# A change to a kernel

A Trainium2 kernel in raw Bass. Each change is traced through the code before it is run; then its result is given, and at the end why.

## The inputs

From the reference program:

~~~python
kernel_name = 'mk_gnn_resnorm_d4_gnn_r32_ae50f5'
~~~

The reference program's inputs, by name, type and shape:

~~~text
x: float32 [3125, 128]
src: int32 [100000]
dst: int32 [100000]
edge_type_500: int32 [100000]
L0_gnn_rel_emb: float32 [500, 128]
L0_gnn_W_neighbor: float32 [128, 128]
L0_gnn_loop_weight: float32 [128, 128]
L1_gnn_query_kernel: float32 [128, 128]
L1_gnn_query_bias: float32 [128]
L1_gnn_key_kernel: float32 [128, 128]
L1_gnn_key_bias: float32 [128]
L1_gnn_kernel: float32 [128, 128]
L1_gnn_bias: float32 [128]
L2_gnn_weight: float32 [128, 128]
L3_gnn_W1: float32 [128, 128]
L3_gnn_b1: float32 [128]
L3_gnn_W2: float32 [128, 128]
L3_gnn_b2: float32 [128]
~~~

## The kernel

This version passes the check below. Parts that the changes do not touch are left out, as marked.

~~~python
import concourse.bass as bass
from concourse import mybir
from contextlib import ExitStack
F32, BF16, F16, I32 = mybir.dt.float32, mybir.dt.bfloat16, mybir.dt.float16, mybir.dt.int32
ALU = mybir.AluOpType
ACT = mybir.ActivationFunctionType
AX = mybir.AxisListType
ds = bass.ds
N = 3125
E = 100000
D = 128
P = 128
NREL = 500
SB = -(-N // P)
TB = -(-NREL // P)
CW = 448
NC = -(-N // CW)
NP = NC * CW
EPS = 1e-5
RB = 112
RPC = CW // RB
NRB = NP // RB
W = 12
ND = SB * P
# ... lines 25 to 29 left out
T = 4
# ... lines 31 to 33 left out
WG = 32
NTG = -(-E // (P * G))
QJ = 9
QP = NTG * G // QJ
# ... lines 38 to 45 left out
class Steps:
    def __init__(self, eng, sem, base=0):
        self.eng, self.sem, self.base, self.n = eng, sem, base, 0
    def done(self, ins):
        self.n += 1
        ins.then_inc(self.sem, 1)
    def done_here(self):
        self.n += 1
        self.eng.sem_inc(self.sem, 1)
    def wait(self):
        self.eng.wait_ge(self.sem, self.base + self.n)
    def link(self, ins):
        self.done(ins)
        self.wait()
# ... lines 60 to 64 left out
def allocate(nc, ctx):
    m = Mem()
    sb = lambda name, shape, dt: ctx.enter_context(nc.sbuf_tensor(name, shape, dt))
    m.ident = sb("ident", [P, P], F32)
    m.identb = sb("identb", [P, P], BF16)
    m.eps = sb("eps", [P, RPC], F32)
    m.passed = ctx.enter_context(nc.semaphore("passed"))
    m.minus_half = sb("minus_half", [P, NRB], F32)
    m.ps = ctx.enter_context(nc.psum_tensor("ps", [P, 8, 512], F32))
# ... lines 74 to 79 stand in the diff
        def room(n):
            at[0] += n
            return flat[:, at[0] - n:at[0]]
# ... lines 83 to 85 left out
        low = carve(2, I32)
# ... lines 87 to 92 left out
        row = room(NT)[0:1, :]
        here, ahead, top, width, jump, inside = (room(QJ)[0:QP, :] for _ in range(6))
# ... lines 95 to 114 stand in the diff
        ORDER = (4, 2, 5, 3, 6, 0, 1)
        def load(eng, k, a):
            eng.dma_start(raw[:, k, 0:NG - 1, :],
                          a[0:G6].rearrange("(g p e) -> p g e", g=NG - 1, e=P)).then_inc(loaded[k], 16)
            eng.dma_start(raw[0:r, k, NG - 1, :],
                          a[G6:TF * P].rearrange("(p e) -> p e", e=P)).then_inc(loaded[k], 16)
            eng.dma_start(raw[r:r + 1, k, NG - 1, 0:TR], a[TF * P:E].rearrange("(p e) -> p e", p=1))\
               .then_inc(loaded[k], 16)
# ... lines 123 to 128 left out
        def _(sp):
            load(sp, 0, dst)
            last = dst[E - 1:E].rearrange("(p q e) -> p q e", p=1, q=1)
            with nc.allow_non_contiguous_dma(reason="the last node fills up the last tiles"):
                sp.dma_start(raw[r:r + 1, 0, NG - 1, TR:P].unsqueeze(2), last.to_broadcast([1, P - TR, 1]),
                             allow_slow_non_contiguous=True).then_inc(loaded[0], 16)
                sp.dma_start(raw[r + 1:TG, 0, NG - 1, :].unsqueeze(2), last.to_broadcast([TG - r - 1, P, 1]),
                             allow_slow_non_contiguous=True).then_inc(loaded[0], 16)
            load(sp, 2, typ)
            fill(sp, 2, typ)
            sp.wait_ge(ends_copied, 1)
            sp.dma_start(ends_d.rearrange("k (g p) -> g k p", p=TG), ends_t.rearrange("g (k p) -> g k p", k=2))\
              .then_inc(based, 16)
            sp.wait_ge(based, 16)
            sp.dma_start(row, ends_d[0:1, :]).then_inc(baseb, 16)
            for k, lo, v in ((0, 0, here), (0, 1, ahead), (1, 0, top)):
                sp.dma_start(v, ends_d[k, lo:lo + QP * QJ].rearrange("(p j) -> p j", j=QJ)).then_inc(baseb, 16)
        @block.gpsimd
        def _(pool):
            pool.memset(m.ident[:, :], 0.0).then_inc(zeroed, 1)
            pool.memset(m.identb[:, :], 0.0).then_inc(zeroed, 1)
            pool.wait_ge(zeroed, 2)
            pool.affine_select(out=m.ident[:, :], in_=m.ident[:, :], compare_op=ALU.not_equal, fill=1.0,
                               base=0, pattern=[[-1, P]], channel_multiplier=1).then_inc(idr, 1)
            pool.iota(t.iota[:, :, :], [[1, W * SB], [0, T]], base=0, channel_multiplier=0,
                      allow_small_or_imprecise_dtypes=True)
            pool.memset(m.minus_half[:, :], -0.5)
            pool.memset(m.eps[:, :], EPS)
            pool.affine_select(out=m.identb[:, :], in_=m.identb[:, :], compare_op=ALU.not_equal, fill=1.0,
                               base=0, pattern=[[-1, P]], channel_multiplier=1)
            for h in range(NH - 1):
                pool.memset(t.hot[h][:, :].bitcast(F32), 0.0)
        @block.vector
        def _(v):
# ... lines 163 to 221 left out
        def _(act):
            load(act, 1, src)
            fill(act, 1, src)
            for j in range(14):
                k, h = ORDER[j // 2], j % 2
                n = 4 * TG if h == 0 else 3 * TG
                act.wait_ge(turned, j + 1)
                nc.scalar.activation(t.key[k][:, h * 4 * TG:h * 4 * TG + n], m.bank[j % 6][:, 0:n], ACT.Copy)\
                  .then_inc(copied, 1)
        @block.tensor
        def _(pe):
# ... lines 233 to 238 left out
            for j in range(14):
                k, h = ORDER[j // 2], j % 2
                pe.wait_ge(ready, j // 2 + 1)
                if j >= 6:
                    pe.wait_ge(copied, j - 5)
                for g in range(4 if h == 0 else 3):
                    last = nc.tensor.transpose(m.bank[j % 6][:, g * TG:(g + 1) * TG], fl[:, k, 4 * h + g, :],
                                               m.ident[0:TG, 0:TG])
# ... lines 247 to 252 stand in the diff
        hot = t.hot + [t.spare]
        hot_src = [q[:, 0:T * WG * SB].rearrange("p (b d u) -> p b d u", d=WG, u=T) for q in hot]
        hot_typ = [q[:, T * WG * SB:T * WG * (SB + TB)].rearrange("p (b d u) -> p b d u", d=WG, u=T) for q in hot]
        hot_row = [q[:, T * WG * (SB + TB):HOT].rearrange("p (k n u) -> p k n u", k=2, u=T) for q in hot]
        unread = hot[0][:, 0:T * WG * (SB + TB)].rearrange("p (b d u) -> p b d u", d=WG, u=T)
        shared = [unread[:, :, W + h, 1:2] for h in range(NSH)]
        names = "cleared vacant col_ready mm_done evac bank_free added any_keys any_hot any_used any_copied".split()
        cleared, vacant, col_ready, mm_done, evac, bank_free, added, any_keys, any_hot, any_used, any_copied = \
            (ctx.enter_context(nc.semaphore(n)) for n in names)
        block = ctx.enter_context(nc.Block())
        NW = -(-N // W)
        SA = 512 // WG
        def group_window(s):
            return m.ps[:, 2 * s:2 * s + 2, :].rearrange("p k n -> p (k n)")[:, 0:WG * (SB + TB)]\
                .rearrange("p (b d) -> p b d", d=WG)
        @block.vector
        def _(v):
            v.sem_inc(any_copied, 1)
            def clear_ends():
                v.memset(m.counts[:, :, 0:EDGE], 0.0).then_inc(cleared, 1)
                v.memset(m.counts[:, :, ND - P:ND], 0.0).then_inc(cleared, 1)
            def one_hots(r, h):
                keys = lambda k, n: t.key[k][:, ds(T * r, T)].unsqueeze(1).unsqueeze(1).to_broadcast([P, n, W, T])
# ... lines 276 to 281 left out
            def make(r, h):
                v.wait_ge(mm_done, T * r - T * NH + T)
                one_hots(r, h).then_inc(col_ready, 1)
# ... lines 285 to 301 left out
            with v.Else():
                FAR = 10000.0
# ... lines 304 to 327 left out
        def _(pool):
            bad = pool.value_load(t.bad[0:1, 0:1], min_val=0, max_val=1)
            with pool.If(bad == 0):
                def adds(i, n):
                    base = nc.values_load_multi_w_load_instructions(
                        t.gbase[0:1, ds(BG * i, n)], engines=(mybir.EngineType.Pool,), min_val=0, max_val=N - 1,
                        skip_runtime_bounds_check_because="minima of node numbers")[1]
                    for k in range(n):
                        pool.wait_ge(bank_free, BG * i + k + 1 + 4)
                        pool.wait_ge(added, BG * i + k + NSH)
                        column = m.counts[:, :, ds(base[k], 1)]
                        pool.tensor_tensor(column, column, shared[k % NSH], op=ALU.add).then_inc(added, 1)
                with pool.Fori(0, NBODY) as i:
                    adds(i, BG)
                adds(NBODY, NTG - NBODY * BG)
# ... lines 343 to 421 left out
    s.link(v.tensor_tensor(x, x, parts[0], op=ALU.subtract))
    s.link(v.tensor_copy(parts[1], x))
    s.link(v.tensor_tensor(parts[2], x, parts[1], op=ALU.subtract))
CHUNKS = (4, 4, 4, 4, 3, 3, 3)
NCH = len(CHUNKS)
FIRST = tuple(sum(CHUNKS[:c]) for c in range(NCH + 1))
# ... lines 428 to 432 left out
def conv_chain(nc, m, x2, w2, w3a, b3a, w3b, b3b, out):
    with ExitStack() as ctx:
        sb = lambda name, shape, dt: ctx.enter_context(nc.sbuf_tensor("ch_" + name, shape, dt))
        xf = sb("xf", [P, SB, D], F32)
        pieces = [m.spare[:, 0:3 * SB * D].rearrange("p (k b f) -> p k b f", k=3, f=D), sb("pieces", [P, 3, SB, D], BF16)]
        TS = 3
        rest = m.spare[:, 3 * SB * D:3 * SB * D + TS * 4 * D * 2].bitcast(F32).rearrange("p (i b f) -> p i b f", i=TS, f=D)
# ... lines 440 to 442 left out
        bias = sb("bias", [P, 2, D], F32)
# ... lines 444 to 446 left out
        sem = lambda name: ctx.enter_context(nc.semaphore("ch_" + name))
# ... lines 448 to 452 left out
        block = ctx.enter_context(nc.Block())
# ... lines 454 to 512 left out
        def _(act):
            for c in range(NCH):
                lo, hi = FIRST[c], FIRST[c + 1]
                t = rest[:, c % TS, 0:hi - lo, :]
                act.wait_ge(scaled, c + 1)
                nc.scalar.activation(pieces[0][:, 0, lo:hi, :], t, ACT.Copy).then_inc(first_piece, 1)
                act.wait_ge(cut, c + 1)
                nc.scalar.activation(pieces[0][:, 1, lo:hi, :], t, ACT.Copy).then_inc(second_piece, 1)
            for i in range(3 * NCH):
                n = CHUNKS[i % NCH] * P
                act.wait_ge(summed, i + 1)
                if i >= 2:
                    act.wait_ge(mixed, i - 1)
                nc.scalar.activation(aggt[i % 2][:, 0:n], bank_agg[i % 2][:, 0:n], ACT.Copy).then_inc(aggt_ready, 1)
# ... lines 527 to 546 left out
        def _(v):
            s = Steps(v, step)
            wide = lambda a, lo, hi: a[:, lo:hi].unsqueeze(2).to_broadcast([P, hi - lo, D])
# ... lines 550 to 581 left out
            def split(t, q, lo, hi):
                s.link(v.tensor_copy(q[:, 0, lo:hi, :], t))
                s.link(v.tensor_tensor(t, t, q[:, 0, lo:hi, :], op=ALU.subtract))
                s.link(v.tensor_copy(q[:, 1, lo:hi, :], t))
                v.tensor_tensor(q[:, 2, lo:hi, :], t, q[:, 1, lo:hi, :], op=ALU.subtract).then_inc(pieces_ready, 1)
# ... lines 587 to 613 left out
HEADS = 8
HD = D // HEADS
NX = 6
KS = NX * HD
KM = KS + 3
Q_PIECES = (0, 1, 0, 1, 2, 0)
K_PIECES = (0, 0, 1, 1, 0, 2)
VW = 32
# ... lines 622 to 634 stand in the diff
        rows = [m.spare[:, i * ND:(i + 1) * ND] for i in range(NB)]
        rest = m.spare[:, NB * ND:TB * ND].bitcast(F32)
        vals = rest[:, 0:8 * D].rearrange("p (j h w) -> p j h w", h=HEADS, w=VW)
# ... lines 638 to 641 left out
        xr = sb("xr", [P, 4, D], F32)
        aggt = sb("aggt", [P, 4 * D], F32)
        xt = sb("xt", [P, 4 * D], F32)
# ... lines 645 to 650 stand in the diff
        rel_parts = [cuts[1][:, k, :].rearrange("p (b f) -> p b f", f=D) for k in range(3)]
        rel_out = [y[:, :, :].rearrange("p b f -> p (b f)"), xr[:, :, :].rearrange("p b f -> p (b f)")]
        st = rest[:, 12 * D:12 * D + 24].rearrange("p (j k) -> p j k", j=4)
        mv = rest[:, 12 * D + 24:12 * D + 32].rearrange("p (j k) -> p j k", j=4)
        sd = rest[:, 12 * D + 32:12 * D + 36]
        sem = lambda name: ctx.enter_context(nc.semaphore("fl_" + name))
        (w_loaded, clipped, rooted_degrees, first_piece, cut, second_piece, pieces_ready, summed, looped,
         agg_loaded, agg_added, xr_loaded, xr_used, x0_turned, x0_copied, mixed, rows_read, loop_read, step, normed,
         rooted, finished, x1_turned, x1_copied) = \
            (sem(n) for n in "w_loaded clipped rooted_degrees first_piece cut second_piece pieces_ready "
             "summed looped agg_loaded agg_added xr_loaded xr_used x0_turned x0_copied mixed rows_read loop_read step "
             "normed rooted finished x1_turned x1_copied".split())
        (q_made, q_relued, k_made, k_relued, v_made, vals_ready, vals_filled, q_cut, k_cut, cut_step, turned, evac_act,
# ... lines 664 to 669 stand in the diff
        x_loaded = [sem(f"x_loaded{i}") for i in range(NCH)]
        turned_stored = [sem(f"turned_stored{i}") for i in range(NB)]
        block = ctx.enter_context(nc.Block())
        bank_agg, bank_rows, bank_loop, bank_x, bank_qk, bank_turn = \
# ... lines 674 to 678 left out
        def turns_at(p, u):
# ... lines 680 to 682 left out
            if n == 4 * NGR:
                at = u - 1 + max(0, min(u - 20, 4))
                return range(at, at + (2 if 20 <= u < 24 else 1))
            return range(u - 1, min(u, n))
        def group(p, z):
# ... lines 688 to 690 left out
        def _(sp):
# ... lines 692 to 706 left out
            def load_agg(c):
# ... lines 708 to 713 left out
                sp.dma_start(aggr[:, 0:(hi - lo) * P], aggr_d[:, lo * P:hi * P]).then_inc(agg_loaded, 16)
            def store_turned(i):
                last = NGR * i + NGR - 1
                sp.wait_ge(evac_act, last + 1)
                sp.dma_start(ad[i * P:(i + 1) * P, :], rows[i % NB][:, 0:NP]).then_inc(turned_stored[i % NB], 16)
            def store_cuts(p, k, a, pcs, done, stored):
                lo, hi = FIRST[p], FIRST[p + 1]
                sp.wait_ge(done, p + 1)
# ... lines 722 to 727 stand in the diff
                sp.dma_start(aggr_d[:, lo * P:hi * P], rel_out[c % 2][:, 0:(hi - lo) * P]).then_inc(rel_stored[c % 2], 16)
            sp.dma_start(rel_x[:, 0:full, :], rel[0:full * P, :].rearrange("(b p) f -> p b f", p=P))\
              .then_inc(rel_loaded, 16)
            sp.wait_ge(rel_filled, 1)
            sp.dma_start(rel_x[0:NREL - full * P, full, :], rel[full * P:NREL, :]).then_inc(rel_loaded, 16)
# ... lines 733 to 748 left out
            for p in range(NCH):
# ... lines 750 to 761 left out
                sp.dma_start(vd[lo * P:hi * P, :].rearrange("(j p) f -> p j f", p=P),
                             vals[:, 0:hi - lo, :, :].rearrange("p j h w -> p j (h w)")).then_inc(v_stored, 16)
# ... lines 764 to 772 stand in the diff
                sp.wait_ge(turned_stored[i], 16 * len(range(i, SB, NB)))
        @block.tensor
        def _(pe):
# ... lines 776 to 829 left out
            def degree(i):
# ... lines 831 to 839 left out
            done = AHEAD
            for c in range(NCH):
                n, at = CHUNKS[c] * P, FIRST[c] * P
# ... lines 843 to 851 left out
            for c in range(NCH + 1):
# ... lines 853 to 855 left out
                for u in range(SB):
                    if c < NCH:
                        n, at = CHUNKS[c] * P, FIRST[c] * P
                        if u == 0 and c >= 2:
                            pe.wait_ge(agg_added, c - 1)
                        if c == 0 and u in FIRST:
                            pe.wait_ge(pieces_ready, FIRST.index(u) + 1)
# ... lines 863 to 867 left out
                    if c:
# ... lines 869 to 874 stand in the diff
                eng.wait_ge(turned_stored[i % NB], 16 * (i // NB))
            eng.wait_ge(turned, n + 1)
            lo, hi = 4 * g, min(4 * g + 4, SB)
            copy(rows[i % NB][:, lo * P:hi * P], bank_turn[n % 2][:, 0:(hi - lo) * P]).then_inc(done, 1)
        @block.scalar
        def _(act):
# ... lines 881 to 899 left out
            for p in range(NCH):
                nb = CHUNKS[p]
                n = nb * P
                for u in range(SB):
                    if u == 0:
# ... lines 905 to 910 stand in the diff
                        copy(xt[:, 0:n], bank_x[:, 0:n]).then_inc(x1_copied, 1)
                    elif u == 14:
# ... lines 913 to 915 left out
                        nc.scalar.activation(qk[0][:, 0:n], bank_qk[:, 0:n], ACT.Relu, bias=b2[:, 0:1]).then_inc(q_relued, 1)
                    elif u == 16:
                        act.wait_ge(v_made, p + 1)
# ... lines 919 to 921 left out
                        copy(vals[:, 0:nb, :, 0:HD], bank_loop[:, 0:nb * D].rearrange("p (j h f) -> p j h f", j=nb, h=HEADS))\
                            .then_inc(vals_ready, 1)
                    elif u == 17:
# ... lines 925 to 930 stand in the diff
        @block.gpsimd
        def _(pool):
            for k, norm in enumerate((m.in_norm_s, m.loop_norm_s)):
                pool.wait_ge(clipped, k + 1)
                pool.tensor_tensor(norm[:, :], norm[:, :], m.minus_half[:, 0:SB], op=ALU.pow).then_inc(rooted_degrees, 1)
            for c in range(NCH):
                nb = CHUNKS[c]
                pool.wait_ge(summed, c + 1)
                for b in range(FIRST[c], FIRST[c + 1]):
                    a = m.at[:, b, b * P:(b + 1) * P]
                    pool.tensor_tensor(a, a, m.identb[:, :], op=ALU.add).then_inc(looped, 1)
                pool.wait_ge(normed, c + 1)
                pool.tensor_tensor(sd[:, 0:nb], mv[:, 0:nb, 1], m.eps[:, 0:nb], op=ALU.add).then_inc(rooted, 1)
                pool.wait_ge(rooted, 2 * c + 1)
                pool.tensor_tensor(sd[:, 0:nb], sd[:, 0:nb], m.minus_half[:, 0:nb], op=ALU.pow).then_inc(rooted, 1)
        @block.vector
        def _(v):
# ... lines 948 to 966 left out
            v.memset(vals[:, :, :, HD + 1:VW], 0.0).then_inc(vals_filled, 1)
            v.memset(vals[:, :, :, HD:HD + 1], 1.0).then_inc(vals_filled, 1)
            s, cs = Steps(v, step), Steps(v, cut_step)
            def split_a(k, n):
                cs.link(v.tensor_copy(cuts[k][:, 0, 0:n], qk[k][:, 0:n]))
                cs.link(v.tensor_tensor(qk[k][:, 0:n], qk[k][:, 0:n], cuts[k][:, 0, 0:n], op=ALU.subtract))
# ... lines 973 to 978 stand in the diff
                n = nb * P
                yc = y[:, 0:nb, :]
                for u in range(SB):
# ... lines 982 to 1018 left out
                    elif u == 16:
                        v.wait_ge(q_relued, p + 1)
                        if p:
# ... lines 1022 to 1027 stand in the diff
                    elif u == 20:
# ... lines 1029 to 1126 stand in the diff
        k = [sb(f"k{i}", [KM, HEADS, P], BF16) for i in range(DG)]
        vv = [sb(f"v{i}", [P, HEADS, VW], F32) for i in range(DG)]
        a = [sb(f"a{i}", [P, CW], BF16) for i in range(DG)]
        NQ = NE // 2
        more = sb("e", [P, 4, CW], F32)
# ... lines 1132 to 1139 left out
        xr = m.spare[0:RB, (NQ - 1) * 8 * CW:(NQ - 1) * 8 * CW + 2 * RPC * D].bitcast(F32)\
# ... lines 1141 to 1148 left out
        sems = {n: ctx.enter_context(nc.semaphore("att_" + n)) for n in names}
# ... lines 1150 to 1156 left out
        q_loaded = [ctx.enter_context(nc.semaphore(f"att_q{i}")) for i in range(HEADS // 2)]
        slot_loaded = [ctx.enter_context(nc.semaphore(f"att_slot{i}")) for i in range(DG)]
        block = ctx.enter_context(nc.Block())
# ... lines 1160 to 1163 left out
        def _(sp):
# ... lines 1165 to 1290 left out
        def _(act):
            act.wait_ge(neg_copied, 1)
            for z in range(3):
                act.dma_start(q[KS + z:KS + z + 1, :, :], neg[z * HEADS:(z + 1) * HEADS, 0:CW]).then_inc(neg_placed, 16)
            act.wait_ge(neg_turned, 2)
            nc.scalar.activation(neg[:, 4 * P:16 * P].rearrange("p (k n) -> p k n", n=4 * P), m.ps[0:3 * HEADS, 1:4, :],
                                 ACT.Copy).then_inc(neg_copied, 1)
            for n in range(NC * PB):
                if n == NE - 2:
                    act.wait_ge(neg_stored, 48)
                    act.wait_ge(neg_placed, 48)
                if n >= NE:
                    act.wait_ge(summed, (n - NE) // 2 + 1 + S0)
                act.wait_ge(scored, n + 1)
                nc.scalar.activation(e[n % NE][:, :, :], m.ps[:, 2 * (n % NS):2 * (n % NS) + 2, 0:CW],
                                     ACT.Exp).then_inc(exped, 1)
        @block.vector
        def _(v):
# ... lines 1309 to 1317 left out
            v.tensor_copy(neg[:, 0:4 * P], m.ps[0:3 * HEADS, 0, :]).then_inc(neg_copied, 1)
            v.wait_ge(neg_turned, 2)
            v.tensor_copy(neg[:, 16 * P:24 * P].rearrange("p (k n) -> p k n", n=4 * P), m.ps[0:3 * HEADS, 4:6, :])
            v.tensor_copy(neg[:, 24 * P:ND], m.ps[0:3 * HEADS, 6, 0:P]).then_inc(neg_copied, 1)
            def weights(c, i, halves=range(2)):
                v.wait_ge(slot_loaded[i % DG], 48 * (c * NDG + i // DG + 1))
                for d in halves:
# ... lines 1325 to 1331 stand in the diff
                    weights(c, i)
            def take_sums(c):
                v.wait_ge(summed, PB // 2 * (c + 1) + S0)
                v.wait_ge(out_free, c + 1)
                v.tensor_copy(acc[:, :, :], m.ps[:, 2 * NS:2 * NS + 2, 0:CW]).then_inc(acc_ready, 1)
# ... lines 1337 to 1375 left out
def build_program(nc, x, src, dst, edge_type_500, L0_gnn_rel_emb, L0_gnn_W_neighbor, L0_gnn_loop_weight,
                  L1_gnn_query_kernel, L1_gnn_query_bias, L1_gnn_key_kernel, L1_gnn_key_bias, L1_gnn_kernel,
                  L1_gnn_bias, L2_gnn_weight, L3_gnn_W1, L3_gnn_b1, L3_gnn_W2, L3_gnn_b2, out):
    def dram(name, shape, dt):
        return nc.dram_tensor(name, shape, dt, kind="Internal").ap()
    x1, x2 = (dram(f"state{i}", [ND, D], F32) for i in (1, 2))
# ... lines 1382 to 1387 stand in the diff
        m = allocate(nc, ctx)
        m.counts = sb("counts", [P, SB + TB, ND], BF16)
        m.at, t_rt = m.counts[:, 0:SB, :], m.counts[:, SB:SB + TB, :]
        m.spare = t_rt.rearrange("p b d -> p (b d)")
        with ExitStack() as tctx:
# ... lines 1393 to 1405 left out
            with ExitStack() as hctx:
                t.hot = [hctx.enter_context(nc.sbuf_tensor(f"hot{h}", [P, HOT], BF16)) for h in range(NH - 1)]
                edge_tables(nc, m, src, dst, edge_type_500, ends_d, t)
# ... lines 1409 to 1419 stand in the diff
          "L1_gnn_query_kernel", "L1_gnn_query_bias", "L1_gnn_key_kernel", "L1_gnn_key_bias", "L1_gnn_kernel",
          "L1_gnn_bias", "L2_gnn_weight", "L3_gnn_W1", "L3_gnn_b1", "L3_gnn_W2", "L3_gnn_b2"]
def kernel(**inputs):
# ... lines 1423 to 1428 left out
    for name in _NAMES:
        a = np.ascontiguousarray(inputs[name])
        arrays[f"in_{name}"] = a
        args.append(nc.dram_tensor(f"in_{name}", a.shape, mybir.dt.from_np(a.dtype), kind="ExternalInput").ap())
    args.append(nc.dram_tensor("out", (N, D), F32, kind="ExternalOutput").ap())
# ... lines 1434 to 1436 left out
~~~

## The check

Each version is built for the chip and then run in the instruction-level simulator with its race detector on. The run must end, and the outputs must be finite and agree with the reference within bounds. A version can fail by a data race, a semaphore race, a deadlock, NaN or inf, wrong values, a read of memory that it has not written, or a refusal by the build. The simulator fills memory that was never written with NaN and refuses most reads of bytes that still belong to an earlier tile. The race detector takes semaphore waits and drains, with what follows from them, as order. Queue order serves between TensorE's matmuls and transposes, except in the row-tile case below; on another engine it does not order a compute instruction's write after an earlier compute instruction's read, whatever the distance. It also counts as data races, when nothing orders them, two engines on one PSUM bank and 32-partition quadrant, reads included; two matmuls from different row tiles of one tiling mode into one bank and quadrant; and two Pool instructions in which different Q7 cores both read or both write the same 16 partitions, the cores being counted from each operand's start partition. A wait on an engine's compute instruction covers its earlier compute instructions. Most reads of SBUF or PSUM bytes last written under another tensor's name are refused, padding included.

## Change 1, to the kernel above

~~~diff
--- before.py
+++ after.py
@@ -74,6 +74,10 @@
     m.bank = [m.ps[:, i, :] for i in range(8)]
     return m
 def edge_tables(nc, m, src, dst, typ, ends_d, t):
+    sems = []
+    def sem(name):
+        sems.append(nc.alloc_semaphore(name=name))
+        return sems[-1]
     with ExitStack() as ctx:
         flat = m.at[:, :, :].rearrange("p b d -> p (b d)")[0:TG, :].bitcast(F32)
         size, at = NG * P, [0]
@@ -95,20 +99,20 @@
         gtop = room(QJ // G)[0:QP, :]
         worst = room(2)[0:QP, :]
         badf = room(4)[0:1, :]
-        loaded = [ctx.enter_context(nc.semaphore(f"edges_loaded{k}")) for k in range(3)]
-        ended = ctx.enter_context(nc.semaphore("ends_ready"))
-        ends_turned = ctx.enter_context(nc.semaphore("ends_turned"))
-        ends_copied = ctx.enter_context(nc.semaphore("ends_copied"))
-        based = ctx.enter_context(nc.semaphore("bases_stored"))
-        baseb = ctx.enter_context(nc.semaphore("bases_back"))
-        ready = ctx.enter_context(nc.semaphore("tables_ready"))
-        idr = ctx.enter_context(nc.semaphore("ident_ready"))
-        turned = ctx.enter_context(nc.semaphore("tables_turned"))
-        copied = ctx.enter_context(nc.semaphore("tables_copied"))
-        cleared = ctx.enter_context(nc.semaphore("banks_cleared"))
-        dstep = ctx.enter_context(nc.semaphore("dve_step"))
-        judged = ctx.enter_context(nc.semaphore("order_judged"))
-        zeroed = ctx.enter_context(nc.semaphore("pool_step"))
+        loaded = [sem(f"edges_loaded{k}") for k in range(3)]
+        ended = sem("ends_ready")
+        ends_turned = sem("ends_turned")
+        ends_copied = sem("ends_copied")
+        based = sem("bases_stored")
+        baseb = sem("bases_back")
+        ready = sem("tables_ready")
+        idr = sem("ident_ready")
+        turned = sem("tables_turned")
+        copied = sem("tables_copied")
+        cleared = sem("banks_cleared")
+        dstep = sem("dve_step")
+        judged = sem("order_judged")
+        zeroed = sem("pool_step")
         block = ctx.enter_context(nc.Block())
         G6 = (NG - 1) * TG * P
         r = TF - (NG - 1) * TG
@@ -247,6 +251,7 @@
                 last.then_inc(turned, 1)
             pe.wait_ge(judged, 1)
             nc.tensor.transpose(m.bank[7][0:1, 0:QP], worst[:, 0:1], m.ident[0:QP, 0:QP]).then_inc(ends_turned, 1)
+    nc.clear_and_free_semaphores(sems)
 def count_edges(nc, m, t):
     with ExitStack() as ctx:
         sb = lambda name, shape, dt: ctx.enter_context(nc.sbuf_tensor(name, shape, dt))
@@ -622,13 +627,18 @@
 DG = 5
 NDG = SB // DG
 NS = 3
-PARTS = ((0, 1536), (1536, NP))
-FAR = -1.0e30
+PAIR_W = (256, 256, 256, 256, 192, 192, 160)
+PAIR_AT = tuple(sum(PAIR_W[:c]) for c in range(len(PAIR_W) + 1))
+PAIRS = PAIR_AT[-1]
+PARTS = ((0, PAIR_AT[3]), (PAIR_AT[3], PAIRS))
+PAIRED = 6
+FINITE = 1.0e30
+ALONE_AFTER = (1, 3)
 AHEAD = 13
 EARLY = 3
 NE = 8
 LAG = 3
-def first_layer(nc, m, ad, types, rel, aggr_d, x0, weight, loop_weight, wq, bq, wk, bk, wv, x1, qs, ks, vd):
+def first_layer(nc, m, ad, types, rel, aggr_d, x0, weight, loop_weight, wq, bq, wk, bk, wv, x1, qs, ks, kd, vd):
     with ExitStack() as ctx:
         sb = lambda name, shape, dt: ctx.enter_context(nc.sbuf_tensor("fl_" + name, shape, dt))
         NB = 3
@@ -645,6 +655,12 @@
         y = sb("y", [P, 4, D], F32)
         qk = [sb(f"qk{k}", [P, 4 * D], F32) for k in range(2)]
         cuts = [sb(f"cuts{k}", [P, 3, 4 * D], BF16) for k in range(2)]
+        PR = PAIRED * HD
+        gap = xt[0:PR, 0:2 * D]
+        gap_cuts = qk[1][0:PR, 0:3 * D].bitcast(BF16).rearrange("p (k n) -> p k n", k=3)
+        tops = rest[:, 12 * D + 36:12 * D + 36 + 2 * NCH].rearrange("p (k c) -> p k c", k=2)
+        bound = rest[:, 12 * D + 36 + 2 * NCH:12 * D + 39 + 2 * NCH]
+        all_ones = xr[:, 0, :]
         ones = cuts[0][:, :, :].rearrange("p k n -> p (k n)")[:, 0:(KM - KS) * HEADS * ND // P]
         raw = [q.rearrange("p (b f) -> p b f", f=D) for q in (xt[:, :], aggt[:, :], qk[1][:, :])]
         rel_x = qk[0][:, :].rearrange("p (b f) -> p b f", f=D)
@@ -664,6 +680,8 @@
          q_stored, k_stored, v_stored, x1_stored, ones_filled, ones_stored) = \
             (sem(n) for n in "q_made q_relued k_made k_relued v_made vals_ready vals_filled q_cut k_cut cut_step turned "
              "evac_act q_stored k_stored v_stored x1_stored ones_filled ones_stored".split())
+        gap_made, gap_cut, gap_stored, topped, bounded, topped_by_chunk = \
+            (sem(n) for n in "gap_made gap_cut gap_stored topped bounded topped_by_chunk".split())
         rel_loaded, rel_filled, rel_cut, rel_summed, rel_copied, counted = \
             (sem(n) for n in "rel_loaded rel_filled rel_cut rel_summed rel_copied counted".split())
         rel_stored = [sem(f"rel_stored{i}") for i in range(2)]
@@ -722,6 +740,11 @@
                 for g in range(NX):
                     sp.dma_start(a[g * HD:(g + 1) * HD, :, lo * P:hi * P].rearrange("r h n -> h r n"),
                                  cuts[k][:, pcs[g], 0:(hi - lo) * P]).then_inc(stored, 16)
+            def store_gaps(p):
+                sp.wait_ge(gap_cut, p + 1)
+                for g in range(NX):
+                    sp.dma_start(kd[g * HD:(g + 1) * HD, :, PAIR_AT[p]:PAIR_AT[p + 1]].rearrange("r h n -> h r n"),
+                                 gap_cuts[:, K_PIECES[g], 0:PAIR_W[p]]).then_inc(gap_stored, 16)
             def store_rel(c):
                 lo, hi = FIRST[c], FIRST[c + 1]
                 sp.wait_ge(rel_copied, c + 1)
@@ -764,9 +787,11 @@
                 store_cuts(p, 1, ks, K_PIECES, k_cut, k_stored)
                 for i in range(lo + 2, hi):
                     store_turned(i)
+                store_gaps(p)
             sp.wait_ge(x1_stored, 16 * NCH)
             sp.wait_ge(q_stored, 16 * NX * NCH)
             sp.wait_ge(k_stored, 16 * NX * NCH)
+            sp.wait_ge(gap_stored, 16 * NX * NCH)
             sp.wait_ge(v_stored, 16 * NCH)
             sp.wait_ge(ones_stored, 16)
             for i in range(NB):
@@ -869,6 +894,9 @@
                         tasks(c - 1, u)
                         for z in turns_at(c - 1, u):
                             turn(c - 1, z)
+            pe.wait_ge(topped, 3)
+            pe.wait_ge(x1_copied, NCH)
+            nc.tensor.matmul(bank_x[:, 0:1], all_ones, bound[:, 2:3], start=True, stop=True).then_inc(bounded, 1)
         def evacuate(eng, copy, done, p, z):
             n, i, g = group(p, z)
             if i >= NB:
@@ -905,6 +933,7 @@
                         act.wait_ge(x0_turned, p + 1)
                         if p:
                             act.wait_ge(k_made, p)
+                            act.wait_ge(gap_cut, p)
                         copy(xt[:, 0:n], bank_x[:, 0:n]).then_inc(x0_copied, 1)
                     elif u == 12:
                         act.wait_ge(x1_turned, p + 1)
@@ -925,6 +954,7 @@
                         act.wait_ge(k_made, p + 1)
                         if p:
                             act.wait_ge(k_cut, p)
+                            act.wait_ge(gap_stored, 16 * NX * p)
                         nc.scalar.activation(qk[1][:, 0:n], bank_qk[:, 0:n], ACT.Relu, bias=b2[:, 1:2]).then_inc(k_relued, 1)
                     for z in turns_at(p, u):
                         evacuate(act, copy, evac_act, p, z)
@@ -973,6 +1003,11 @@
             def split_b(k, n, done):
                 cs.link(v.tensor_copy(cuts[k][:, 1, 0:n], qk[k][:, 0:n]))
                 v.tensor_tensor(cuts[k][:, 2, 0:n], qk[k][:, 0:n], cuts[k][:, 1, 0:n], op=ALU.subtract).then_inc(done, 1)
+            def split_gap(n):
+                cs.link(v.tensor_copy(gap_cuts[:, 0, 0:n], gap[:, 0:n]))
+                cs.link(v.tensor_tensor(gap[:, 0:n], gap[:, 0:n], gap_cuts[:, 0, 0:n], op=ALU.subtract))
+                cs.link(v.tensor_copy(gap_cuts[:, 1, 0:n], gap[:, 0:n]))
+                v.tensor_tensor(gap_cuts[:, 2, 0:n], gap[:, 0:n], gap_cuts[:, 1, 0:n], op=ALU.subtract).then_inc(gap_cut, 1)
             for p in range(NCH):
                 lo, hi = FIRST[p], FIRST[p + 1]
                 nb = hi - lo
@@ -1022,6 +1057,7 @@
                             v.wait_ge(q_stored, 16 * NX * p)
                         else:
                             v.wait_ge(ones_stored, 16)
+                        v.tensor_reduce(tops[:, 0, p:p + 1], qk[0][:, 0:n], axis=AX.X, op=ALU.max).then_inc(topped_by_chunk, 1)
                         split_a(0, n)
                     elif u == 17:
                         split_b(0, n, q_cut)
@@ -1029,98 +1065,237 @@
                         v.wait_ge(k_relued, p + 1)
                         if p:
                             v.wait_ge(k_stored, 16 * NX * p)
+                        v.tensor_reduce(tops[:, 1, p:p + 1], qk[1][:, 0:n], axis=AX.X, op=ALU.max).then_inc(topped_by_chunk, 1)
+                        v.wait_ge(v_made, p + 1)
+                        w2 = PAIR_W[p]
+                        v.tensor_tensor(gap[:, 0:w2], qk[1][0:PR, 0:w2], qk[1][0:PR, w2:2 * w2], op=ALU.subtract)\
+                         .then_inc(gap_made, 1)
+                        v.wait_ge(gap_made, p + 1)
                         split_a(1, n)
                     elif u == 22:
                         split_b(1, n, k_cut)
-def score_maxima(nc, m, qs, ks, mall):
+                    elif u == 23:
+                        v.wait_ge(k_cut, p + 1)
+                        split_gap(PAIR_W[p])
+            v.wait_ge(topped_by_chunk, 2 * NCH)
+            ts = Steps(v, topped)
+            v.wait_ge(xr_used, NCH)
+            ts.done(v.memset(all_ones, 1.0))
+            ts.link(v.tensor_reduce(bound[:, 0:2], tops[:, :, :], axis=AX.X, op=ALU.max))
+            ts.link(v.tensor_tensor(bound[:, 2:3], bound[:, 0:1], bound[:, 1:2], op=ALU.mult))
+            v.wait_ge(bounded, 1)
+            v.tensor_single_scalar(m.limit[:, :], bank_x[:, 0:1], 2.0, op=ALU.mult)
+def score_maxima(nc, m, qs, ks, kd, mall):
     with ExitStack() as c2:
         sb2 = lambda name, shape, dt: c2.enter_context(nc.sbuf_tensor("max_" + name, shape, dt))
         HH = HEADS
-        more = sb2("keys", [KS, HH // 2, NP], BF16)
-        kk = [m.spare[0:KS, h * NP:(h + 1) * NP] for h in range(HH // 2)] + [more[:, h, :] for h in range(HH // 2)]
-        q = [sb2(f"q{i}", [KS, HH, P], BF16) for i in range(2)]
-        NM = 3
         NPT = len(PARTS)
         PW = max(hi - lo for lo, hi in PARTS)
-        mask = [sb2(f"mask{i}", [P, PW], BF16) for i in range(NM)]
-        far = sb2("far", [P, P], BF16)
-        mx = [sb2(f"mx{i}", [P, HH, len(PARTS)], F32) for i in range(2)]
-        one = sb2("one", [P, 1], F32)
-        degree = [sb2(f"degree{i}", [P, SB], F32) for i in range(NPT)]
-        names = "scored maxed masked counted far_ready".split()
-        sems = {n: c2.enter_context(nc.semaphore("max_" + n)) for n in names}
-        scored, maxed, masked, counted, far_ready = (sems[n] for n in names)
-        q_loaded = [c2.enter_context(nc.semaphore(f"max_q_loaded{i}")) for i in range(2)]
-        head_loaded = [c2.enter_context(nc.semaphore(f"max_head_loaded{h}")) for h in range(3)]
+        more = sb2("keys", [KS, HH // 2, 2, PAIRS], BF16)
+        spare = m.spare[0:KS, 0:HH * PAIRS].rearrange("p (h z n) -> p h z n", z=2, n=PAIRS)
+        kk = [spare[:, h] for h in range(HH // 2)] + [more[:, h] for h in range(HH // 2)]
+        tail = m.spare[:, HH * PAIRS:HH * PAIRS + 2 * P]
+        minus = tail[:, 0:P]
+        mx = [tail[:, P + 64 * i:P + 64 * i + 64].bitcast(F32).rearrange("p (h k) -> p h k", h=HH) for i in range(2)]
+        q = [sb2(f"q{i}", [KS, HH, P], BF16) for i in range(2)]
+        far_b = [sb2(f"far_b{i}", [P, PW], BF16) for i in range(2)]
+        far_a = [sb2(f"far_a{i}", [P, PW], BF16) for i in range(2)]
+        rise_a = sb2("rise", [P, PW], F32)
+        pads = m.at[:, :, NP:ND].bitcast(F32)
+        ND_PIECES = 4
+        DPW = NP // ND_PIECES
+        degree = sb2("degree", [P, SB, ND_PIECES], F32)
+        sem = lambda name: c2.enter_context(nc.semaphore("max_" + name))
+        half_scored, scored, risen, half_maxed, maxed = (sem(n) for n in "half_scored scored risen half_maxed maxed".split())
+        far_a_made, far_b_made, far_gap_made, counted, ready = \
+            (sem(n) for n in "far_a_made far_b_made far_gap_made counted ready".split())
+        q_loaded = [sem(f"q_loaded{i}") for i in range(2)]
+        NKG = 4
+        keys_loaded = [sem(f"keys_loaded{i}") for i in range(NKG)]
         block = c2.enter_context(nc.Block())
-        per = NPT * HH
-        halves = [m.ps[:, 4 * i:4 * i + 4, :].rearrange("p k n -> p (k n)") for i in range(2)]
+        lows = [m.ps[:, 4 * i:4 * i + 2, :].rearrange("p k n -> p (k n)") for i in range(2)]
+        highs = [m.ps[:, 4 * i + 2:4 * i + 4, :].rearrange("p k n -> p (k n)") for i in range(2)]
+        NR = NPT * SB
+        alone = list(range(PAIRED, HH))
+        order = [(0, h) for h in alone]
+        for r in range(NR):
+            for h in range(PAIRED):
+                order.append((r, h))
+                if h in ALONE_AFTER and r + 1 < NR:
+                    order.append((r + 1, alone[ALONE_AFTER.index(h)]))
+        NALL = len(order)
+        pairs_to, last_of = [0], {}
+        for n, (r, h) in enumerate(order):
+            pairs_to.append(pairs_to[-1] + (h < PAIRED))
+            last_of[r] = n
+        alones_to = [n - pairs_to[n] for n in range(NALL + 1)]
+        pair_at = [n for n in range(NALL) if order[n][1] < PAIRED]
+        def rise(k, w):
+            return rise_a[:, 0:w] if k % 2 == 0 else pads[:, 0:w // 32, :]
+        def shaped(k, a):
+            return a if k % 2 == 0 else a.rearrange("p (b n) -> p b n", n=32)
+        def width(r):
+            lo, hi = PARTS[r % NPT]
+            return lo, hi - lo
+        def key_pieces(part):
+            return (((0, 3),), ((3, 4), (4, 6), (6, 7)))[part]
+        def key_group(part, h):
+            return 3 if part else 0 if h >= PAIRED else 1 if h < 2 else 2
+        def load_half(eng, h, z, part, loaded):
+            for c0, c1 in key_pieces(part):
+                w, at = PAIR_W[c0], FIRST[c0] * P
+                src = ks[0:KS, h, at:at + 2 * w * (c1 - c0)].rearrange("r (c z n) -> r c z n", z=2, n=w)[:, :, z]
+                eng.dma_start(kk[h][:, z, PAIR_AT[c0]:PAIR_AT[c1]].rearrange("r (c n) -> r c n", n=w), src).then_inc(loaded, 16)
+        def load_keys(eng, part, h):
+            lo, hi = PARTS[part]
+            loaded = keys_loaded[key_group(part, h)]
+            if h < PAIRED:
+                eng.dma_start(kk[h][:, 0, lo:hi], kd[0:KS, h, lo:hi]).then_inc(loaded, 16)
+            else:
+                load_half(eng, h, 0, part, loaded)
+            load_half(eng, h, 1, part, loaded)
+        def key_loads(group):
+            n = 0
+            for part in range(NPT):
+                for h in range(HH):
+                    if key_group(part, h) == group:
+                        k = len(key_pieces(part))
+                        n += k + (1 if h < PAIRED else k)
+            return n
         @block.sync
         def _(sp):
             def load(b, slot):
                 if b >= 2:
-                    sp.wait_ge(scored, per * (b - 1))
+                    sp.wait_ge(scored, last_of[NPT * (b - 2) + NPT - 1] + 1)
                 sp.dma_start(q[slot][:, :, :], qs[0:KS, :, b * P:(b + 1) * P]).then_inc(q_loaded[slot], 16)
             load(0, 0)
-            for h in range(HH):
-                sp.dma_start(kk[h], ks[0:KS, h, 0:NP]).then_inc(head_loaded[(h + 3) // 4], 16)
+            for h in alone:
+                load_keys(sp, 0, h)
+            for h in range(PAIRED):
+                load_keys(sp, 0, h)
             for b in range(1, SB):
                 load(b, b % 2)
         @block.tensor
         def _(pe):
-            pe.wait_ge(far_ready, 1)
-            for b in range(SB):
-                pe.wait_ge(q_loaded[b % 2], 16 * (b // 2 + 1))
-                for part, (lo, hi) in enumerate(PARTS):
-                    for h in range(HH):
-                        n = per * b + HH * part + h
-                        if n in (0, 1, 5):
-                            pe.wait_ge(head_loaded[(h + 3) // 4], (16, 64, 48)[(h + 3) // 4])
-                        if n >= 2:
-                            pe.wait_ge(maxed, n - 1)
-                        for col in range(lo, hi, 512):
-                            w = min(512, hi - col)
-                            nc.tensor.matmul(halves[n % 2][:, col - lo:col - lo + w], q[b % 2][:, h, :],
-                                             kk[h][:, col:col + w], start=True, stop=False)
-                        if h == 0:
-                            pe.wait_ge(masked, NPT * b + part + 1)
-                        for col in range(lo, hi, 512):
-                            w = min(512, hi - col)
-                            last = nc.tensor.matmul(halves[n % 2][:, col - lo:col - lo + w], far[:, :],
-                                                    mask[(NPT * b + part) % NM][:, col - lo:col - lo + w],
-                                                    start=False, stop=True)
-                        last.then_inc(scored, 1)
+            def columns(w):
+                return [(c, min(512, w - c)) for c in range(0, w, 512)]
+            pe.wait_ge(ready, 1)
+            for n, (r, h) in enumerate(order):
+                b = r // NPT
+                lo, w = width(r)
+                pair = h < PAIRED
+                if r % NPT == 0 and h in (0, PAIRED):
+                    pe.wait_ge(q_loaded[b % 2], 16 * (b // 2 + 1))
+                if b == 0:
+                    pe.wait_ge(keys_loaded[key_group(r, h)], 16 * key_loads(key_group(r, h)))
+                if n >= 2:
+                    if order[n - 2][1] < PAIRED:
+                        pe.wait_ge(risen, pairs_to[n - 1])
+                    else:
+                        pe.wait_ge(half_maxed, alones_to[n - 1])
+                for c, k in columns(w):
+                    last = nc.tensor.matmul(lows[n % 2][:, c:c + k], q[b % 2][:, h, :], kk[h][:, 0, lo + c:lo + c + k],
+                                            start=True, stop=not pair)
+                if pair:
+                    pe.wait_ge(far_gap_made, r + 1)
+                    for c, k in columns(w):
+                        last = nc.tensor.matmul(lows[n % 2][:, c:c + k], minus, far_a[r % 2][:, c:c + k],
+                                                start=False, stop=True)
+                last.then_inc(half_scored, 1)
+                if n >= 2:
+                    pe.wait_ge(maxed, n - 1)
+                for c, k in columns(w):
+                    last = nc.tensor.matmul(highs[n % 2][:, c:c + k], q[b % 2][:, h, :], kk[h][:, 1, lo + c:lo + c + k],
+                                            start=True, stop=not pair)
+                if pair:
+                    for c, k in columns(w):
+                        last = nc.tensor.matmul(highs[n % 2][:, c:c + k], minus, far_b[r % 2][:, c:c + k],
+                                                start=False, stop=True)
+                last.then_inc(scored, 1)
         @block.scalar
         def _(act):
-            def make(b, part):
-                r = NPT * b + part
-                lo, hi = PARTS[part]
-                if r >= NM:
-                    act.wait_ge(scored, HH * (r - NM + 1))
-                nc.scalar.activation(mask[r % NM][:, 0:hi - lo], m.at[:, b, lo:hi], ACT.Copy,
-                                     accum_out=degree[part][:, b:b + 1]).then_inc(counted, 1)
-                act.wait_ge(counted, r + 1)
-                nc.scalar.activation(mask[r % NM][:, 0:hi - lo], m.at[:, b, lo:hi], ACT.Relu, bias=one[:, :], scale=-1.0)\
-                    .then_inc(masked, 1)
-            act.wait_ge(far_ready, 2)
-            for b in range(SB):
-                for part in range(NPT):
-                    make(b, part)
+            def count(j):
+                b, i = j // ND_PIECES, j % ND_PIECES
+                a = m.at[:, b, i * DPW:(i + 1) * DPW]
+                if i == 0:
+                    act.wait_ge(far_a_made, NPT * (b + 1))
+                    act.wait_ge(far_b_made, NPT * (b + 1))
+                nc.scalar.activation(a, a, ACT.Copy, accum_out=degree[:, b, i:i + 1]).then_inc(counted, 1)
+            for h in alone:
+                load_keys(act, 1, h)
+            for h in range(PAIRED):
+                load_keys(act, 1, h)
+            for n, (r, h) in enumerate(order):
+                lo, w = width(r)
+                if h < PAIRED:
+                    k = pairs_to[n]
+                    act.wait_ge(half_scored, n + 1)
+                    if k >= 2:
+                        act.wait_ge(maxed, pair_at[k - 2] + 1)
+                    nc.scalar.activation(rise(k, w), shaped(k, lows[n % 2][:, 0:w]), ACT.Relu).then_inc(risen, 1)
+                elif r >= NPT:
+                    count(alones_to[n] - ND_PIECES)
+            for i in range(ND_PIECES):
+                count(ND_PIECES * (SB - 1) + i)
+        @block.gpsimd
+        def _(pool):
+            def make(r, z, to):
+                b, (lo, w) = r // NPT, width(r)
+                for c0, c1 in key_pieces(r % NPT):
+                    wide, at = PAIR_W[c0], FIRST[c0] * P
+                    a = m.at[:, b, at:at + 2 * wide * (c1 - c0)].rearrange("p (c z n) -> p c z n", z=2, n=wide)[:, :, z]
+                    o = to[:, PAIR_AT[c0] - lo:PAIR_AT[c1] - lo].rearrange("p (c n) -> p c n", n=wide)
+                    last = pool.tensor_scalar(o, a, 0.5, m.limit[:, :], op0=ALU.is_lt, op1=ALU.mult)
+                return last
+            for r in range(NR):
+                lo, w = width(r)
+                if r >= 2:
+                    pool.wait_ge(scored, last_of[r - 2] + 1)
+                    pool.wait_ge(far_gap_made, r - 1)
+                make(r, 0, far_a[r % 2]).then_inc(far_a_made, 1)
+                make(r, 1, far_b[r % 2]).then_inc(far_b_made, 1)
+                pool.wait_ge(far_a_made, r + 1)
+                pool.wait_ge(far_b_made, r + 1)
+                pool.wait_ge(half_maxed, len(alone) * (r + 1))
+                pool.tensor_tensor(far_a[r % 2][:, 0:w], far_a[r % 2][:, 0:w], far_b[r % 2][:, 0:w], op=ALU.subtract)\
+                    .then_inc(far_gap_made, 1)
+            pool.wait_ge(maxed, NALL)
+            pool.memset(m.at[:, :, NP:ND], 0.0)
         @block.vector
         def _(v):
-            v.tensor_single_scalar(far[:, :], m.identb[:, :], FAR, op=ALU.mult).then_inc(far_ready, 1)
-            v.memset(one[:, :], 1.0).then_inc(far_ready, 1)
-            for b in range(SB):
-                for part, (lo, hi) in enumerate(PARTS):
-                    for h in range(HH):
-                        n = per * b + HH * part + h
-                        v.wait_ge(scored, n + 1)
-                        v.tensor_reduce(mx[b % 2][:, h, part:part + 1], halves[n % 2][:, 0:hi - lo], axis=AX.X, op=ALU.max)\
-                         .then_inc(maxed, 1)
-                v.wait_ge(maxed, per * (b + 1))
+            v.tensor_single_scalar(minus, m.identb[:, :], -1.0, op=ALU.mult).then_inc(ready, 1)
+            for i in range(2):
+                v.memset(mx[i][:, :, :], 0.0).then_inc(ready, 1)
+            v.wait_ge(ready, 3)
+            def gather(b):
+                v.wait_ge(maxed, last_of[NPT * b + NPT - 1] + 1)
                 v.tensor_reduce(mall[:, b, :], mx[b % 2][:, :, :], axis=AX.X, op=ALU.max)
-            v.wait_ge(counted, NPT * SB)
-            v.tensor_tensor(m.out_norm[:, :], degree[0][:, :], degree[1][:, :], op=ALU.add)
+            for n, (r, h) in enumerate(order):
+                b, part = r // NPT, r % NPT
+                lo, w = width(r)
+                low, high = lows[n % 2][:, 0:w], highs[n % 2][:, 0:w]
+                to = mx[b % 2][:, h, part:part + 1]
+                if h < PAIRED:
+                    k = pairs_to[n]
+                    v.wait_ge(risen, k + 1)
+                    v.wait_ge(scored, n + 1)
+                    v.tensor_tensor_reduce(out=rise(k, w), in0=shaped(k, high), in1=rise(k, w), scale=1.0, scalar=0.0,
+                                           op0=ALU.add, op1=ALU.max, accum_out=to).then_inc(maxed, 1)
+                else:
+                    v.wait_ge(far_a_made, r + 1)
+                    v.wait_ge(half_scored, n + 1)
+                    v.tensor_tensor_reduce(out=low, in0=low, in1=far_a[r % 2][:, 0:w], scale=1.0, scalar=0.0,
+                                           op0=ALU.subtract, op1=ALU.max,
+                                           accum_out=mx[b % 2][:, h, NPT + part:NPT + part + 1]).then_inc(half_maxed, 1)
+                    v.wait_ge(far_b_made, r + 1)
+                    v.wait_ge(scored, n + 1)
+                    v.tensor_tensor_reduce(out=high, in0=high, in1=far_b[r % 2][:, 0:w], scale=1.0, scalar=0.0,
+                                           op0=ALU.subtract, op1=ALU.max, accum_out=to).then_inc(maxed, 1)
+                if part == 0 and b and h == 1:
+                    gather(b - 1)
+            gather(SB - 1)
+            v.wait_ge(counted, ND_PIECES * SB)
+            v.tensor_reduce(m.out_norm[:, :], degree[:, :, :], axis=AX.X, op=ALU.add)
 def attend(nc, m, mall, x1, qs, ks, vd, ad, bias, out):
     with ExitStack() as ctx:
         sb = lambda name, shape, dt: ctx.enter_context(nc.sbuf_tensor("att_" + name, shape, dt))
@@ -1325,7 +1500,7 @@
                     n = 2 * (c * SB + i) + d
                     w = quad[n % NQ]
                     v.wait_ge(exped, 2 * n + 2)
-                    v.scalar_tensor_tensor(w, w, 1.0, a[i % DG][:, :].unsqueeze(1).to_broadcast([P, 4, CW]),
+                    v.scalar_tensor_tensor(w, w, FINITE, a[i % DG][:, :].unsqueeze(1).to_broadcast([P, 4, CW]),
                                            op0=ALU.min, op1=ALU.mult).then_inc(weighed, 1)
             def rest(c):
                 for i in range(3, SB):
@@ -1382,6 +1557,7 @@
     ends_d = dram("ends_d", [2, NT], F32)
     aggr_d = dram("aggr_d", [P, ND], F32)
     qs, ks = (dram(n, [KM, HEADS, ND], BF16) for n in ("queries", "keys"))
+    kd = dram("key_gaps", [KS, PAIRED, PAIRS], BF16)
     vd, ad = dram("values", [ND, HEADS * VW], F32), dram("counts_turned", [ND, NP], BF16)
     with ExitStack() as ctx:
         sb = lambda name, shape, dt: ctx.enter_context(nc.sbuf_tensor(name, shape, dt))
@@ -1409,11 +1585,12 @@
                 count_edges(nc, m, t)
         m.in_norm_s = sb("in_norm_s", [P, SB], F32)
         m.loop_norm_s = sb("loop_norm_s", [P, SB], F32)
-        m.out_norm = sb("out_norm", [P, SB], F32)
+        out_norm = sb("out_norm", [P, SB + 1], F32)
+        m.out_norm, m.limit = out_norm[:, 0:SB], out_norm[:, SB:SB + 1]
         first_layer(nc, m, ad, t_rt, L0_gnn_rel_emb, aggr_d, x, L0_gnn_W_neighbor, L0_gnn_loop_weight, L1_gnn_query_kernel,
-                    L1_gnn_query_bias, L1_gnn_key_kernel, L1_gnn_key_bias, L1_gnn_kernel, x1, qs, ks, vd)
+                    L1_gnn_query_bias, L1_gnn_key_kernel, L1_gnn_key_bias, L1_gnn_kernel, x1, qs, ks, kd, vd)
         mall = sb("maxima", [P, SB, HEADS], F32)
-        score_maxima(nc, m, qs, ks, mall)
+        score_maxima(nc, m, qs, ks, kd, mall)
         attend(nc, m, mall, x1, qs, ks, vd, ad, L1_gnn_bias, x2)
         conv_chain(nc, m, x2, L2_gnn_weight, L3_gnn_W1, L3_gnn_b1, L3_gnn_W2, L3_gnn_b2, out)
 _NAMES = ["x", "src", "dst", "edge_type_500", "L0_gnn_rel_emb", "L0_gnn_W_neighbor", "L0_gnn_loop_weight",
~~~

### Trace

1. Hunks in order.
 - `edge_tables`: its semaphores move from `ctx.enter_context(nc.semaphore(..))` to `nc.alloc_semaphore`, with `nc.clear_and_free_semaphores(sems)` after the stack closes.
 - Constants: `PAIR_W`, `PAIR_AT`, `PARTS`, `PAIRED`, `FINITE`.
 - `first_layer`: `gap` in `xt`, `gap_cuts` in `qk[1]`, `tops` and `bound` in `rest`, `all_ones` in `xr`, six semaphores, `store_gaps` into `kd`, a final matmul into `bank_x`, and `m.limit`.
 - `score_maxima`: rewritten with paired keys, PSUM `lows`/`highs`, `far_a`/`far_b`, `rise` (partly in the pad columns of `m.at`), and the degree count.
 - `attend`: `min` with 1e30. `build_program`: `kd`, and `out_norm` one column wider.

2. Semaphores of `edge_tables`. The inner stack closes the Block first, and the clear comes after it. Could an engine of `count_edges` increment a reused semaphore, for instance `v.sem_inc(any_copied, 1)`, before the clear? The earlier version also released these semaphores after its Block and before the next one. The new call clears at nearly the same place. Whether Block entry fences it is not printed, so this remains a small risk.

3. Shapes. `PAIR_AT` = 0, 256, 512, 768, 1024, 1216, 1408, 1568. The parts are 768 and 800 wide, both under the 1024 columns of two banks. Chunk 6 starts at 2816 and takes 320 columns, ending at 3136 = `NP`. `rest` holds 3200 bf16 = 1600 fp32, and `bound` ends at 1536+39+14 = 1589. `m.spare` holds 12800; the keys take 8·1568 = 12544 and `tail` 256, which is exact. `mx` is 64 bf16 = 32 fp32 = 8×4. `gap_cuts` is 384 fp32 = 768 bf16 = 3×256. The pads are 25×32 = 800 fp32.

4. `gap` in `xt`. DVE at u=20 waits `k_relued` and `v_made` for p+1, so the k and v matmuls have finished with `xt`; q was already consumed. It writes `gap` and waits `gap_made` before `split_a` subtracts in `qk[1]`. At u=23 it waits `k_cut, p+1`, so the reads of `qk[1]` are over before `gap_cuts` overwrites it. ACT at the next u=0 waits `gap_cut, p` before refilling `xt`, and at u=17 waits `gap_stored, 96·p` before refilling `qk[1]`. The `tops` reduces read `qk` before the in-place subtract, whose `cs` wait is on a later DVE instruction and covers them. Closed.

5. Does `store_gaps` deadlock SP? For p it waits for DVE u=23 of p, which needs `k_relued`, `v_made` and `k_cut` of p. SP already waited `k_cut` just before. ACT at p+1 u=0 needs only DVE's `gap_cut`, not the DMA. No cycle is visible.

6. Bound. `topped` reaches 3: the memset, the reduce, the product. PE waits 3 and `x1_copied, NCH`, so `bank_x` has been evacuated. All-ones against q_max·k_max sums all 128 rows, an upper bound on any head's score since both are Relu outputs. DVE waits `bounded` before reading. `xr_used, NCH` guards the memset; its increments are left out.

7. Order list: n=0 (0,6), 1 (0,7), 2 (0,0), 3 (0,1), 4 (1,6), 5 (0,2), 6 (0,3), 7 (1,7), 8 (0,4), 9 (0,5), 10 (1,0). At n=2 PE waits `half_maxed` 1; DVE gives it after `half_scored` 1 and `far_a_made` 1. Then PE waits `far_gap_made` 1, for which Pool needs `half_maxed` 2. DVE gets there through n=0 high and n=1 low, both already issued by PE. At n=10 Pool needs `half_maxed` 4, met at n=7. Pool `make(2)` waits `scored` 10, met at n=9, while (2,6) comes after (1,1). The middle trips repeat this, and the last round has no following alone item. No hang.

8. PSUM. `lows[n%2]` is rewritten after `risen >= pairs_to[n-1]` (ACT was the reader) or `half_maxed >= alones_to[n-1]` (DVE). `highs` waits `maxed >= n-1`. Banks 0-1, 2-3, 4-5, 6-7 are distinct, and each bank gets one start=True before its accumulating matmul. The DVE reduces take one PSUM input and one SBUF input, as the Trainium skill's PSUM page requires, and write fp32. Pool touches only SBUF.

9. `far_a`/`far_b` reuse. Pool at r waits `scored, last_of[r-2]+1`. That PE item itself waited `maxed` two items back, past both alone items of r-2, so DVE's `far_b` reads are covered. DVE's `far_a` reads are covered by `half_maxed`. `rise(k)` waits `maxed` for pair k-2. `mx[b%2]` is rewritten in round 2b-1, after `gather(b-2)`; DVE's waits on `scored` depend on later `maxed` increments, so the read is ordered.

10. Loads. Group 0: 4 DMAs, group 1: 4, group 2: 8, group 3: 6·4+2·6 = 36; `key_loads` gives the same numbers, and each semaphore is waited at its full total. `q[slot]` waits for the last item of block b-2, and the first reader (2b,6) waits `q_loaded`.

11. Degree count. j = 2r+x-4 runs 0..95 for r=2..49, then 96..99 follow: 100 in all. The in-place ACT write of block b waits both far counters at 2(b+1), so Pool's reads are over. The pads are not in 0:3136. The final memset waits `maxed, NALL` and zeroes pad columns, which belong to nodes above 3136, whose results are never output.

12. Values. low = q(kA-kB)-(FA-FB) and high = q·kB-FB, so high+relu(low) is the maximum of the two. F exceeds any score, and the bf16 rounding of F is common to both and exact in the difference. A row's maximum is at least 0, and self loops are present. `min` with 1e30 turns an overflowing exp finite before the multiply by 0, and adjacent terms stay near 1 or below. The fp32 loss near F is tiny.

13. SBUF. Three masks of 3200 B go; `far_a`, `far_b` and `rise` take 3200 B each, and `degree` grows to 400 B. Growth is small.

14. Weighing. Slot reuse, waits and arithmetic close throughout. The riskiest new access is the reuse of `xt`/`qk[1]` for the gap, closed by `act.wait_ge(gap_cut, p)` and `act.wait_ge(gap_stored, 16 * NX * p)`. What remains is the fencing of the moved semaphore clear and the left-out counts. A pass is the forecast.

Verdict before the run: it passes the check (chance of passing: 69 in 100).

### Result

The version failed with a semaphore race.

~~~text
SemaphoreRace: DVE (I-296) increments semaphore 111:any_copied from 0 to 1 but is not ordered after Pool (I-292), which cleared it: on hardware the increment may land before that and be discarded.
~~~

## Trying a fix

Step 2 found this fault and left it as a small risk. Pool I-292 belongs to the new clear, DVE I-296 is `v.sem_inc(any_copied, 1)`, and semaphore 111 is the reused number. A repair has to hold every engine until Pool has cleared.

~~~diff
--- before.py
+++ after.py
@@ -253,4 +253,5 @@
             nc.tensor.transpose(m.bank[7][0:1, 0:QP], worst[:, 0:1], m.ident[0:QP, 0:QP]).then_inc(ends_turned, 1)
     nc.clear_and_free_semaphores(sems)
+    nc.all_engine_barrier()
 def count_edges(nc, m, t):
     with ExitStack() as ctx:
~~~

The barrier makes all engines meet after Pool's clear, so `any_copied` and every other reused semaphore of `count_edges` is first incremented or waited on after it. The batched clear stays. The new risk is the barrier call itself, whose name stands in no printed line of the kernel. The larger risk is a fault in the rewritten `score_maxima` or `first_layer` that the first message hid; the waits there appear to close. Chance of passing: 77 in 100.

The patched version passed the check.

The run confirms that no race, hang or wrong value remains in the check; the patched version was not run on a chip. `nc.all_engine_barrier()` cures the fault and keeps the batched clear. It orders more than the one pair, since all engines meet after the clear, so no first step of `count_edges` can start before it. The try said that a repair has to hold every engine until the clear; that is more than the rule asks, which is an order only for what touches the reused semaphores. Giving `count_edges` semaphores whose numbers are not among the cleared ones should also avoid this race. The waits called apparently closed showed no second fault.

## Why change 1 failed

An increment must be ordered after an earlier clear of the same semaphore. The rule comes from the message; the Trainium skill's overview supports it, since engines have separate instruction streams and meet only through semaphores. By the message, a chip could discard the increment.

The kernel before the change had the same `sem_inc`. Its semaphores came from `nc.semaphore` contexts, and what their exit emits is not printed, so what protected it is not shown.

The trace in hindsight. Step 2 went wrong. It named the exact instruction, `v.sem_inc(any_copied, 1)`, and asked the right question. It then excused the change because "The new call clears at nearly the same place" as the earlier release, and left it open whether Block entry fences it, as a small risk. Replacing context-managed semaphores by `alloc_semaphore` with an explicit clear was the very thing changed, so the old release proved nothing. Step 14 listed this as a remainder and still forecast a pass.

The recounts in steps 3, 7, 10 and 11 hold: 1568 pair columns, ten items before (1,0), 4, 4, 8 and 36 loads, and 100 counts. Step 13 is loosely worded: each `far_a` or `far_b` buffer is 1600 B, so each pair of buffers takes 3200 B. Its "Growth is small" is wrong in sign: by the printed shapes the SBUF tensors of `score_maxima` other than the keys and `q` fall from 10188 B to 10000 B per partition, and `out_norm` grows by 4 B. The patched version leaves those parts alone.

To carry over. Where a change clears and frees semaphores by an explicit call, check whether the next section can be given the same numbers, and whether each engine's first increment there is ordered after the clear. An increment that opens an engine's body with no wait before it is the first to test.
